# A change to a kernel

A Trainium2 kernel in raw Bass. Each change is traced through the code before it is run; then its result is given, and at the end why.

## The kernel

This version passes the check below. Parts that the changes do not touch are left out, as marked.

~~~python
from contextlib import ExitStack
import concourse.bass as bass
from concourse import mybir
F32 = mybir.dt.float32
F32R = mybir.dt.float32r
BF16 = mybir.dt.bfloat16
I32 = mybir.dt.int32
U8 = mybir.dt.uint8
ALU = mybir.AluOpType
ACT = mybir.ActivationFunctionType
AX = mybir.AxisListType.X
P = 128
def flamingo_gated_layer(nc, x, ctx_768, mask, g_xattn, g_ffn, ln_x_g, ln_x_b, ln_l_g, ln_l_b, qn_g, kn_g,
                         Wq, Wkv, Wlkv, Wo, bo, w_router, w1, b1, w2, b2, out):
    B, S, D = x.shape
    _, SC, DC = ctx_768.shape
    DH = qn_g.shape[0]
    H = Wq.shape[0] // DH
    NE = w_router.shape[1]
    HID = w1.shape[2]
    T = S // P
    NT = T + 1
    EC = D // P
    QK = 2 * H * DH
# ... lines 25 to 33 stand in the diff
    SAFE = 60.0
    TM = 256
    MH = TM // P
    NTOK = B * S
    REGION = NTOK + TM
    ROW = D + 2
    HC = HID // P
# ... lines 41 to 44 left out
    with persistent, nc.allow_non_contiguous_dma(reason="columns of parameters, a few bytes each"):
# ... lines 46 to 50 left out
        b1_raw = persistent.enter_context(nc.sbuf_tensor("b1_raw", [P, HC], F32))
        b2_raw = persistent.enter_context(nc.sbuf_tensor("b2_raw", [P, D], F32))
        w1_raw = persistent.enter_context(nc.sbuf_tensor("w1_raw", [P, EC, HID], F32))
        w2_raw = persistent.enter_context(nc.sbuf_tensor("w2_raw", [P, HC, D], F32))
        ident = persistent.enter_context(nc.sbuf_tensor("ident", [P, P], F32))
        with ExitStack() as ctx:
            def sb(name, shape, dt=F32):
                return ctx.enter_context(nc.sbuf_tensor(name, shape, dt))
            def sem(name):
                return ctx.enter_context(nc.semaphore(name))
# ... lines 61 to 66 left out
            router = sb("router", [P, EC, NE])
            tri = sb("tri", [P, P], BF16)
            ones = sb("ones", [P, P], BF16)
            gl = sb("gl", [P, EC])
            bl = sb("bl", [P, EC])
            gx = sb("gx", [P, 2])
            bx = sb("bx", [P, 2])
# ... lines 74 to 82 left out
            shift = sb("shift", [P, 1])
            minus_half = sb("minus_half", [P, 16])
# ... lines 85 to 90 left out
            mask_u8 = sb("mask_u8", [SC, 1], U8)
            mask_bias = sb("mask_bias", [SC, 1])
# ... lines 93 to 96 left out
            xn = sb("xn", [P, T, D])
            cn = sb("cn", [SC, 2 * P])
            xb = sb("xb", [P, T, D])
            lnf = sb("lnf", [P, 2, HALF])
            ln_hi = sb("ln_hi", [P, EC, S], F32R)
            ln_lo = sb("ln_lo", [P, EC, S], F32R)
            lc_hi = sb("lc_hi", [P, 2, P], F32R)
            lc_lo = sb("lc_lo", [P, 2, P], F32R)
            big = sb("big", [P, 2 * T * ROW])
            qk_sb = sb("qk_sb", [P, 3, QK])
            sq = sb("sq", [P, 2, QK])
# ... lines 108 to 110 left out
            qkd = sb("qkd", [P, 2, 2 * QK])
# ... lines 112 to 116 left out
            mv2 = sb("mv2", [P, T, 2])
            var2 = sb("var2", [P, T])
            rstd2 = sb("rstd2", [P, T])
            lg = sb("lg", [P, T, NE])
            lmax = sb("lmax", [P, T])
            lz = sb("lz", [P, T, NE])
            pe_ = sb("pe_", [P, T, NE])
# ... lines 124 to 131 left out
            chosen = sb("chosen", [P, T * NE], BF16)
            base = sb("base", [P, T + 1, NE])
            slot = sb("slot", [P, T, NE])
# ... lines 135 to 142 left out
            tile_id = sb("tile_id", [P, NTILES])
            begun = sb("begun", [P, NTILES, NE])
            jumped = sb("jumped", [P, NTILES, NE])
            row_f = sb("row_f", [P, NTILES])
# ... lines 147 to 157 stand in the diff
            wst_c = big[:, 2048:2048 + 4 * 2 * P].rearrange("p (b e) -> p b e", b=4)
            rows = [big[:, k * T * ROW:(k + 1) * T * ROW].rearrange("p (t r) -> p t r", t=T) for k in range(2)]
            psS = [ctx.enter_context(nc.psum_tensor(f"psS{i}", [P, S], F32)) for i in range(2)]
            psO = [ctx.enter_context(nc.psum_tensor(f"psO{i}", [P, S], F32)) for i in range(2)]
# ... lines 162 to 165 left out
            pool_const = sem("pool_const")
            dve_const = sem("dve_const")
# ... lines 168 to 171 left out
            seq_loaded = sem("seq_loaded")
# ... lines 173 to 176 left out
            xn_ready = sem("xn_ready")
            xb_ready = sem("xb_ready")
            mask_cut = sem("mask_cut")
            mask_ready = sem("mask_ready")
            xT_done = sem("xT_done")
            lnf_ready = sem("lnf_ready")
            ln_hi_ready = sem("ln_hi_ready")
            ln_ready = sem("ln_ready")
# ... lines 185 to 194 left out
            exp_done = sem("exp_done")
            av_done = sem("av_done")
            den_ready = sem("den_ready")
            o_read = sem("o_read")
            att_hi_ready = sem("att_hi_ready")
            att_ready = sem("att_ready")
            o_done = sem("o_done")
            x2_ready = sem("x2_ready")
            x2_stored = sem("x2_stored")
            st2_ready = sem("st2_ready")
            mv2_ready = sem("mv2_ready")
            var2_ready = sem("var2_ready")
            rstd2_ready = sem("rstd2_ready")
            y_ready = sem("y_ready")
            y2_ready = sem("y2_ready")
            yT_done = sem("yT_done")
            yT_ready = sem("yT_ready")
            logits_done = sem("logits_done")
            route = sem("route")
            ez_ready = sem("ez_ready")
            chosen_ready = sem("chosen_ready")
            rank_done = sem("rank_done")
            base_ready = sem("base_ready")
            plan_ready = sem("plan_ready")
            slots_ready = sem("slots_ready")
            scattered = sem("scattered")
            dump_zeroed = sem("dump_zeroed")
            zero_ready = sem("zero_ready")
            raw_loaded = sem("raw_loaded")
            passed = sem("passed")
            NCONST = 16
            NPOOL = 16
            ROUTE = 21
            block = ctx.enter_context(nc.Block())
            def load_sequence(sp, b):
                sp.dma_start(xr[:], x[bass.ds(b, 1)].rearrange("a (t p) d -> p (a t) d", p=P)).then_inc(seq_loaded, 16)
                sp.dma_start(cr[:], ctx_768[bass.ds(b, 1)].rearrange("a s d -> (a s) d")).then_inc(seq_loaded, 16)
                sp.dma_start(mask_u8[:], mask[bass.ds(b, 1)].rearrange("a s -> s a")).then_inc(seq_loaded, 16)
            def store_tokens(sp, b):
                sp.wait_ge(x2_ready, b * T + T)
                sp.dma_start(total[bass.ds(b * S, S)].rearrange("(t p) d -> p t d", p=P), xb[:]).then_inc(x2_stored, 16)
# ... lines 236 to 244 stand in the diff
                f = lambda o, n: o[:, n * HALF:(n + 1) * HALF]
                two = lambda a: a.rearrange("p (c n) -> p c n", c=2)
                yield f(psS[0], 0), w_hi[:, 0, 0:QK], w_lo[:, 0, 0:QK]
                yield f(psS[0], 1), w_hi[:, 1, 0:QK], w_lo[:, 1, 0:QK]
                yield two(f(psS[1], 0)), w_hi[:, :, QK:768], w_lo[:, :, QK:768]
                yield two(f(psS[1], 1)), wo_hi[:], wo_lo[:]
# ... lines 251 to 262 stand in the diff
                sp.dma_start(wst_l, Wlkv.rearrange("(b p) e -> p b e", p=P)).then_inc(weights_loaded, 16)
                sp.dma_start(wst_c[:, :, 0:DC], Wkv.rearrange("(b p) e -> p b e", p=P)).then_inc(weights_loaded, 16)
                sp.dma_start(wst_o, Wo.rearrange("(b p) e -> p b e", p=P)).then_inc(weights_loaded, 16)
                load_sequence(sp, 0)
                sp.wait_ge(pool_const, NPOOL)
                column = lambda v: v.rearrange("(d a) -> d a", a=1)
                wide = lambda v: v.rearrange("(a d) -> a d", a=1)
                for dst, src in (
# ... lines 271 to 273 left out
                    (qg[0:DH, :], column(qn_g)), (qg[DH:P, :], column(qn_g)),
                    (kg[0:DH, :], column(kn_g)), (kg[DH:P, :], column(kn_g)),
                    (qg_row[:], wide(qn_g).to_broadcast([P, DH])), (kg_row[:], wide(kn_g).to_broadcast([P, DH])),
                    (gate_raw[:, 0:1], wide(g_xattn).to_broadcast([P, 1])),
                    (gate_raw[:, 1:2], wide(g_ffn).to_broadcast([P, 1])),
                    (bo_row[:], wide(bo).to_broadcast([P, D])),
# ... lines 280 to 287 stand in the diff
                sp.dma_start(total[NTOK:NTOK + TM].rearrange("(t p) d -> p t d", p=P),
                             pad_rows[:, :, 0:D]).then_inc(dump_zeroed, 16)
                with sp.Fori(0, B - 1) as b:
                    sp.wait_ge(xn_ready, b * 3 + 3)
                    sp.sem_inc(passed, 1)
                    sp.wait_ge(xb_ready, b + 1)
# ... lines 294 to 300 stand in the diff
            @block.gpsimd
            def _(pool):
                pool.memset(ident[:], 0.0).then_inc(pool_const, 1)
                pool.memset(tri[:], 1.0).then_inc(pool_const, 1)
                pool.memset(ones[:], 1.0).then_inc(pool_const, 1)
                pool.memset(minus_half[:], -0.5).then_inc(pool_const, 1)
# ... lines 307 to 313 left out
                pool.wait_ge(pool_const, NPOOL)
                pool.affine_select(out=ident[:], in_=ident[:], compare_op=ALU.not_equal, fill=1.0, base=0,
                                   pattern=[[-1, P]], channel_multiplier=1).then_inc(ident_ready, 1)
                pool.affine_select(out=tri[:], in_=tri[:], compare_op=ALU.is_gt, fill=0.0, base=0,
                                   pattern=[[1, P]], channel_multiplier=-1).then_inc(ident_ready, 1)
                pool.iota(iota_i[:, 0:8], [[1, 8]], base=0, channel_multiplier=0).then_inc(iota_done, 1)
# ... lines 320 to 340 stand in the diff
                    for t in range(T):
                        for k in range(2):
# ... lines 343 to 351 stand in the diff
                act.activation(gate[:], gate_raw[:], ACT.Tanh).then_inc(gate_ready, 1)
# ... lines 353 to 359 stand in the diff
                        act.activation(hi, src, ACT.Copy).then_inc(ln_hi_ready, 1)
                    def read_projection(t):
                        act.wait_ge(proj_done, b * NT + (t + 1))
                        if t >= 3:
                            act.wait_ge(qkd_ready, b * NT + (t - 2))
# ... lines 365 to 377 left out
                    def heads_hi(t):
                        act.wait_ge(qkT_done, b * NT + (t + 1))
                        ps = psS[t % 2]
                        if t < T:
                            act.activation(Q1[:, :, t * P:(t + 1) * P], ps[:, 0:512].rearrange("p (h n) -> p h n", h=H),
                                           ACT.Copy, scale=gqk[:, 0:1])
                            act.activation(K1[:, :, t * P:(t + 1) * P], ps[:, 512:1024].rearrange("p (h n) -> p h n", h=H),
                                           ACT.Copy).then_inc(qk_hi_ready, 1)
# ... lines 386 to 400 stand in the diff
                        p = P if kt < T else SC
                        bias = shift[:, 0:1] if kt < T else mask_bias[:, 0:1]
                        act.wait_ge(s_done, b * NI + (i + 1))
# ... lines 404 to 420 stand in the diff
                dve.tensor_copy(expert_id[:], iota_i[:, 0:8])
                dve.tensor_copy(token_id[:], iota_i[:, 8:16])
                dve.tensor_copy(tile_id[:], tile_i[:])
                dve.tensor_scalar(region0[:], iota_i[:, 0:8], float(REGION), None, ALU.mult).then_inc(dve_const, 1)
# ... lines 425 to 435 left out
                dve.tensor_scalar(tbo[:], bo_row[:], gate[:, 0:1], None, ALU.mult).then_inc(dve_const, 1)
                dve.wait_ge(dve_const, 5)
                dve.tensor_scalar(shift[:], shift[:], -SCALE * DH, SAFE, ALU.mult, ALU.add).then_inc(dve_const, 1)
                dve.wait_ge(dve_const, 7)
                dve.tensor_scalar(shift[:], shift[:], 0.0, None, ALU.min).then_inc(dve_const, 1)
                dve.wait_ge(dve_const, 8)
# ... lines 442 to 453 stand in the diff
                        dve.bn_aggr(mv[:, t, :], stats[:, t, :])
                    dve.bn_aggr(mv[0:SC, T, :], stats[0:SC, T, :]).then_inc(mv_ready, 1)
# ... lines 456 to 464 stand in the diff
                    for t in range(T):
# ... lines 466 to 478 stand in the diff
                    def norm_lo(g):
                        dve.wait_ge(ln_hi_ready, b * GROUPS + (g + 1))
                        src, hi, lo = norm_group(g)
                        dve.tensor_tensor(lo, src, hi.bitcast(F32), ALU.subtract).then_inc(ln_ready, 1)
                    for g in range(GROUPS + 1):
                        if g < GROUPS:
# ... lines 485 to 490 stand in the diff
                        if t >= 2:
                            dve.wait_ge(rr_ready, b * NT + (t - 1))
                        dve.tensor_reduce(ss[0:p, t % 2, 0:n], sq[0:p, t % 2, 0:n * DH].rearrange("p (h d) -> p h d", d=DH),
                                          AX, ALU.add).then_inc(ss_ready, 1)
                        dve.wait_ge(ss_ready, b * NT + (t + 1))
                        dve.tensor_scalar(ssm[0:p, t % 2, 0:n], ss[0:p, t % 2, 0:n], 1.0 / DH, RMS_EPS * RMS_EPS, ALU.mult,
                                          ALU.max).then_inc(ssm_ready, 1)
                    def scale_heads(t):
# ... lines 499 to 502 left out
                        for k in range(2):
                            ins = dve.tensor_tensor(
# ... lines 505 to 508 left out
                    def heads_lo(t):
                        dve.wait_ge(qk_hi_ready, b * NT + (t + 1))
                        ps = psS[t % 2]
                        if t < T:
                            cols = slice(t * P, (t + 1) * P)
# ... lines 514 to 517 left out
                            dve.tensor_tensor(K2[:, :, cols], ps[0:DH, 512:1024].rearrange("p (h n) -> p h n", h=H),
                                              K1[0:DH, :, cols].bitcast(F32), ALU.subtract).then_inc(qk_ready, 1)
                        else:
                            dve.tensor_tensor(K2[:, :, S:S + SC], ps[0:DH, 512:512 + H * SC].rearrange("p (h n) -> p h n", h=H),
                                              K1[0:DH, :, S:S + SC].bitcast(F32), ALU.subtract).then_inc(qk_ready, 1)
                    for t in range(NT + 2):
                        if t < NT:
# ... lines 525 to 551 stand in the diff
                    for t in range(T):
                        ins = dve.bn_aggr(mv2[:, t, :], st2[:, t, :])
# ... lines 554 to 563 stand in the diff
                        ins.then_inc(route, 1)
                        dve.wait_ge(route, b * ROUTE + step[0])
# ... lines 566 to 572 stand in the diff
                    then_step(dve.tensor_reduce(psum_[:], pe_[:], AX, ALU.add))
                    then_step(dve.reciprocal(psum_[:], psum_[:]))
                    then_step(dve.tensor_tensor(prob[:], pe_[:], wide(psum_[:]), ALU.mult))
                    p_now = prob
                    for k in range(2):
                        then_step(dve.tensor_reduce(top[:, k, :], p_now[:], AX, ALU.max))
# ... lines 579 to 587 left out
                    dve.tensor_tensor(chosen[:].rearrange("p (t e) -> p t e", t=T), hot[:, 0], hot[:, 1],
                                      ALU.add).then_inc(chosen_ready, 1)
                    for k in range(2):
                        dve.tensor_scalar(rows[k][:, :, D:D + 1].rearrange("p t a -> p (t a)"), token_id[:], 0.0, None, ALU.add)
                        ins = dve.tensor_scalar(rows[k][:, :, D + 1:D + 2].rearrange("p t a -> p (t a)"), top[:, k, :], gate[:, 1:2],
                                                None, ALU.mult)
                    then_step(ins)
# ... lines 595 to 604 stand in the diff
                    dve.wait_ge(base_ready, b * (T + 2) + T + 1)
                    dve.tensor_copy(base[:, 0, :], base[:, T, :]).then_inc(base_ready, 1)
                    dve.tensor_copy(slot_i[:], slot_f[:]).then_inc(slots_ready, 1)
# ... lines 608 to 613 stand in the diff
                    ins.then_inc(plan_ready, 1)
                    dve.wait_ge(plan_ready, plan_step[0])
                wide_t = lambda a: a.unsqueeze(1).to_broadcast([P, NTILES, NE])
                wide_e = lambda a: a.unsqueeze(2).to_broadcast([P, NTILES, NE])
                count = base[:, 0, :]
                dve.tensor_tensor(pad_at[:], count, region0[:], ALU.add)
# ... lines 620 to 639 left out
            def _(pe):
# ... lines 641 to 649 left out
                for n, (ps, col, src, g) in enumerate(turned):
                    ins = pe.transpose(ps[:, col:col + P], src, ident[:])
                    if n + 1 == len(turned) or turned[n + 1][3] != g:
                        ins.then_inc(wT_done, 1)
                pe.wait_ge(w_ready, GROUPS_W)
                def passes(o, parts):
# ... lines 656 to 666 stand in the diff
                            for t in range(HT):
# ... lines 668 to 676 stand in the diff
                        if t < T:
                            cols = slice(t * P, (t + 1) * P)
                            pairs = lambda f: [p for c in range(EC) for p in (
                                (ln_hi[:, c, cols], w_hi[:, c, f]), (ln_hi[:, c, cols], w_lo[:, c, f]),
                                (ln_lo[:, c, cols], w_hi[:, c, f]))]
# ... lines 682 to 687 left out
                    def turn_heads(t):
# ... lines 689 to 694 left out
                        for j in range(n):
                            col = (j if t < T else H) * P if t < T else HALF + j * SC
                            ins = pe.transpose(psS[t % 2][:, col:col + p], qkd[0:p, t % 2, j * P:(j + 1) * P], ident[0:p, 0:p])
                        ins.then_inc(qkT_done, 1)
                    for t in range(NT + 2):
                        if t < NT:
# ... lines 701 to 706 stand in the diff
                            pe.wait_ge(exp_done, b * NI + (i - 1))
                        keys = slice(kt * P, (kt + 1) * P)
                        for n in range(2):
                            pe.matmul(psS[i % 2][:, n * HALF:(n + 1) * HALF], K1[:, h, keys], Q1[:, h, n * HALF:(n + 1) * HALF],
                                      start=True, stop=False)
                        for n in range(2):
                            ins = pe.matmul(psS[i % 2][:, n * HALF:(n + 1) * HALF], K2[:, h, keys],
                                            Q1[0:DH, h, n * HALF:(n + 1) * HALF], start=False, stop=True)
                        ins.then_inc(s_done, 1)
                    def values(i):
# ... lines 717 to 723 stand in the diff
                                            pr[i % NP_RING][0:p, n * HALF:(n + 1) * HALF], start=(kt == 0), stop=(kt == KT - 1))
                        ins.then_inc(av_done, 1)
                    pe.wait_ge(qk_ready, b * NT + NT)
# ... lines 727 to 757 stand in the diff
    NE, D, HID = w1.shape
    EC, HC = D // P, HID // P
    MH, ROW = pad_rows.shape[1:]
# ... lines 761 to 765 left out
    w1_raw, w2_raw, b1_raw, b2_raw = raw
    NTILES = tile_row.shape[1]
    with ExitStack() as ctx:
        def sb(name, shape, dt=F32):
            return ctx.enter_context(nc.sbuf_tensor(name, shape, dt))
        def sem(name):
            return ctx.enter_context(nc.semaphore(name))
# ... lines 773 to 790 left out
        psX = ctx.enter_context(nc.psum_tensor("psX", [P, EC, TM], F32))
        psY = [ctx.enter_context(nc.psum_tensor(f"psY{i}", [P, 512], F32)) for i in range(MH)]
# ... lines 793 to 795 left out
        xT_done = sem("xT_done2")
# ... lines 797 to 800 left out
        raw_loaded = sem("raw_loaded2")
# ... lines 802 to 812 left out
        y_ready = sem("y_ready2")
# ... lines 814 to 816 left out
        passed = sem("passed2")
# ... lines 818 to 908 left out
        def _(dve):
# ... lines 910 to 918 left out
            def cut(parts, first, ready):
                for k, (raw, hi, lo) in enumerate(parts):
                    dve.wait_ge(w_hi_ready, first + (k + 1))
                    ins = dve.tensor_tensor(lo, raw, hi.bitcast(F32), ALU.subtract)
# ... lines 923 to 1028 left out
~~~

## The check

Each version is built for the chip and then run in the instruction-level simulator with its race detector on. The run must end, and the outputs must be finite and agree with the reference within bounds. A version can fail by a data race, a semaphore race, a deadlock, NaN or inf, wrong values, a read of memory that it has not written, or a refusal by the build. The simulator fills memory that was never written with NaN and refuses most reads of bytes that still belong to an earlier tile. The race detector takes semaphore waits and drains, with what follows from them, as order. Queue order serves between TensorE's matmuls and transposes, except in the row-tile case below; on another engine it does not order a compute instruction's write after an earlier compute instruction's read, whatever the distance. It also counts as data races, when nothing orders them, two engines on one PSUM bank and 32-partition quadrant, reads included; two matmuls from different row tiles of one tiling mode into one bank and quadrant; and two Pool instructions in which different Q7 cores both read or both write the same 16 partitions, the cores being counted from each operand's start partition. A wait on an engine's compute instruction covers its earlier compute instructions. Most reads of SBUF or PSUM bytes last written under another tensor's name are refused, padding included.

## Change 1, to the kernel above

~~~diff
--- before.py
+++ after.py
@@ -25,9 +25,11 @@
     HALF = S // 2
     HT = T // 2
     GROUPS_W = 6
-    GROUPS = 2 + 2 * EC
+    LATENT_GROUPS = 2 * EC
+    GROUPS = LATENT_GROUPS + 2
     KT = NT
     NI = H * KT
+    OUT_SLOTS = 3
     NP_RING = 3
     EPS, RMS_EPS = 1e-5, 1e-8
     SCALE = float(DH) ** -0.5
@@ -147,11 +149,10 @@
             expert_f = sb("expert_f", [P, NTILES])
             last_f = sb("last_f", [P, NTILES])
             att_hi, att_lo = ln_hi, ln_lo
-            pr = [xn[:, 0:HT, :].rearrange("p t d -> p (t d)"), xn[:, HT:T, :].rearrange("p t d -> p (t d)"),
-                  sq[:].rearrange("p t d -> p (t d)")]
+            pr = [w1_raw[:, 0, :], w1_raw[:, 1, :], sq[:].rearrange("p t d -> p (t d)")]
             den = lnf[:].rearrange("p t d -> p (t d)")
             attf = qkd
-            yT = qkd
+            yT = w2_raw[:].rearrange("p c d -> p (c d)").rearrange("p (c s) -> p c s", c=EC)
             wst_q = big[:, 0:512].rearrange("p (b e) -> p b e", b=2)
             wst_l = big[:, 512:1536].rearrange("p (b e) -> p b e", b=4)
             wst_o = big[:, 1536:2048].rearrange("p (b e) -> p b e", b=2)
@@ -236,9 +237,10 @@
             def value_slots(t, p):
                 return Vt[0:p, t, :].rearrange("p (i s d) -> p i s d", i=2, s=4)[:, :, 0:4:3, :]
             def norm_group(g):
-                if g < 2:
-                    return lnf[:, g % 2, 0:SC], lc_hi[:, g, 0:SC], lc_lo[:, g, 0:SC]
-                hb, c = divmod(g - 2, EC)
+                if g >= LATENT_GROUPS:
+                    c = g - LATENT_GROUPS
+                    return lnf[:, g % 2, 0:SC], lc_hi[:, c, 0:SC], lc_lo[:, c, 0:SC]
+                hb, c = divmod(g, EC)
                 cols = slice(hb * HALF, (hb + 1) * HALF)
                 return lnf[:, g % 2, :], ln_hi[:, c, cols], ln_lo[:, c, cols]
             def weight_groups():
@@ -251,12 +253,13 @@
                 yield f(psO[0], 0), wc_hi[:, 0, :], wc_lo[:, 0, :]
                 yield f(psO[0], 1), wc_hi[:, 1, :], wc_lo[:, 1, :]
             def norm_psum(g):
-                if g < 2:
-                    return psO[0][:, g * HALF:g * HALF + SC]
-                hb, c = divmod(g - 2, EC)
+                if g >= LATENT_GROUPS:
+                    return psO[1][:, (g - LATENT_GROUPS) * HALF:(g - LATENT_GROUPS) * HALF + SC]
+                hb, c = divmod(g, EC)
                 return psS[hb][:, c * HALF:(c + 1) * HALF]
             def out_psum(t):
-                return psS[(t % 4) // 2][:, (t % 2) * HALF:(t % 2) * HALF + D]
+                n = t % OUT_SLOTS
+                return psO[n // 2][:, (n % 2) * HALF:(n % 2) * HALF + D]
             @block.sync
             def _(sp):
                 sp.dma_start(wst_q, Wq.rearrange("(b p) e -> p b e", p=P)).then_inc(weights_loaded, 16)
@@ -280,8 +283,6 @@
                     (router[:], w_router.rearrange("(c p) e -> p c e", p=P)),
                 ):
                     sp.dma_start(dst, src).then_inc(consts_loaded, 16)
-                sp.dma_start(w1_raw[:], w1[0].rearrange("(c p) h -> p c h", p=P)).then_inc(raw_loaded, 16)
-                sp.dma_start(w2_raw[:], w2[0].rearrange("(c p) d -> p c d", p=P)).then_inc(raw_loaded, 16)
                 sp.dma_start(b1_raw[:], b1[0].rearrange("(c p) -> p c", p=P)).then_inc(raw_loaded, 16)
                 sp.dma_start(b2_raw[:], b2[0:1].to_broadcast([P, D])).then_inc(raw_loaded, 16)
                 sp.wait_ge(zero_ready, 1)
@@ -294,7 +295,11 @@
                     sp.wait_ge(mask_ready, b + 1)
                     load_sequence(sp, b + 1)
                     store_tokens(sp, b)
+                sp.wait_ge(av_done, B * NI)
+                sp.dma_start(w1_raw[:], w1[0].rearrange("(c p) h -> p c h", p=P)).then_inc(raw_loaded, 16)
                 store_tokens(sp, B - 1)
+                sp.wait_ge(logits_done, B)
+                sp.dma_start(w2_raw[:], w2[0].rearrange("(c p) d -> p c d", p=P)).then_inc(raw_loaded, 16)
                 sp.wait_ge(x2_stored, 16 * B)
                 sp.wait_ge(dump_zeroed, 16)
                 sp.wait_ge(raw_loaded, 64)
@@ -320,21 +325,20 @@
                 pool.iota(iota_i[:, 8:16], [[P, 8]], base=0, channel_multiplier=1).then_inc(iota_done, 1)
                 pool.iota(tile_i[:], [[1, NTILES]], base=0, channel_multiplier=0).then_inc(iota_done, 1)
                 pool.engine_nop().then_inc(zero_ready, 1)
-                with pool.Fori(0, B) as b:
+                def norm_root(b):
                     pool.wait_ge(var_ready, b + 1)
                     pool.tensor_tensor(rstd[:], var_in[:], minus_half[:, 0:NT], ALU.pow).then_inc(rstd_ready, 1)
+                def head_roots(b):
                     for t in range(NT):
                         n = 8 if t < T else H
                         p = P if t < T else SC
                         pool.wait_ge(ssm_ready, b * NT + (t + 1))
                         pool.tensor_tensor(rr[0:p, t % 2, 0:n], ssm[0:p, t % 2, 0:n], minus_half[0:p, 0:n],
                                            ALU.pow).then_inc(rr_ready, 1)
-                    pool.wait_ge(dve_const, 6)
-                    pool.wait_ge(seq_loaded, b * 48 + 48)
+                def residual(b):
                     pool.tensor_tensor(xb[:], xr[:], tbo[:].unsqueeze(1).to_broadcast([P, T, D]),
                                        ALU.add).then_inc(xb_ready, 1)
-                    pool.wait_ge(var2_ready, b + 1)
-                    pool.tensor_tensor(rstd2[:], var2[:], minus_half[:, 0:T], ALU.pow).then_inc(rstd2_ready, 1)
+                def scatter(b):
                     pool.wait_ge(slots_ready, b + 1)
                     pool.wait_ge(y2_ready, b + 1)
                     pool.sem_inc(passed, 1)
@@ -343,9 +347,30 @@
                             pool.indirect_dma_start(routed, bass.IndirectOffsetOnAxis(ap=slot_i[:, k, t:t + 1], axis=0),
                                                     rows[k][:, t, :], None,
                                                     bounds_check=NE * REGION - 1).then_inc(scattered, 16)
-                    pool.wait_ge(scattered, b * (32 * T) + 32 * T)
-                    pool.wait_ge(x2_stored, b * 16 + 16)
+                def second_root(b):
+                    pool.wait_ge(var2_ready, b + 1)
+                    pool.tensor_tensor(rstd2[:], var2[:], minus_half[:, 0:T], ALU.pow).then_inc(rstd2_ready, 1)
+                norm_root(0)
+                head_roots(0)
+                pool.wait_ge(dve_const, 6)
+                pool.wait_ge(seq_loaded, 48)
+                residual(0)
+                norm_root(1)
+                with pool.Fori(1, B) as b:
+                    second_root(b - 1)
+                    head_roots(b)
+                    pool.wait_ge(x2_stored, b * 16)
+                    pool.wait_ge(y_ready, b * T)
                     pool.sem_inc(passed, 1)
+                    residual(b)
+                    scatter(b - 1)
+                    with pool.If(b < B - 1):
+                        norm_root(b + 1)
+                    pool.wait_ge(scattered, b * (32 * T))
+                    pool.sem_inc(passed, 1)
+                second_root(B - 1)
+                scatter(B - 1)
+                pool.wait_ge(scattered, B * (32 * T))
             @block.scalar
             def _(act):
                 act.wait_ge(consts_loaded, 16 * NCONST)
@@ -353,7 +378,8 @@
                 for g, (src, dst, _) in enumerate(weight_groups()):
                     act.wait_ge(wT_done, g + 1)
                     act.activation(dst, src, ACT.Copy).then_inc(w_hi_ready, 1)
-                with act.Fori(0, B) as b:
+                act.wait_ge(dve_const, 6)
+                def front(b, with_router):
                     for g in range(GROUPS):
                         act.wait_ge(lnf_ready, b * GROUPS + (g + 1))
                         src, hi, _ = norm_group(g)
@@ -386,15 +412,30 @@
                         else:
                             act.activation(K1[:, :, S:S + SC], ps[:, 512:512 + H * SC].rearrange("p (h n) -> p h n", h=H),
                                            ACT.Copy).then_inc(qk_hi_ready, 1)
-                    act.wait_ge(dve_const, 6)
                     for t in range(NT + 2):
                         if t < NT:
                             read_projection(t)
                         if t >= 2:
                             heads_hi(t - 2)
+                    if with_router:
+                        turned_rows(b - 1)
+                def turned_rows(b):
+                    for hb in range(2):
+                        act.wait_ge(yT_done, b * 2 + (hb + 1))
+                        act.activation(yT[:, :, hb * HALF:(hb + 1) * HALF],
+                                       psO[1 - hb][:].rearrange("p (c n) -> p c n", c=EC), ACT.Copy).then_inc(yT_ready, 1)
+                def router_exp(b):
+                    act.wait_ge(route, b * ROUTE + 3)
+                    act.activation(pe_[:], lz[:], ACT.Exp).then_inc(ez_ready, 1)
+                def second_rows(b):
+                    act.wait_ge(y_ready, b * T + T)
+                    act.activation(rows[1][:, :, 0:D], rows[0][:, :, 0:D], ACT.Copy).then_inc(y2_ready, 1)
+                def attention(b, with_router):
                     def attention_hi(c):
-                        act.wait_ge(o_read, b * H + 2 * (c + 1))
-                        act.activation(att_hi[:, c, :], attf[:, c, :], ACT.Copy).then_inc(att_hi_ready, 1)
+                        for n in range(2):
+                            act.wait_ge(o_read, b * 2 * H + (4 * c + 3 + n))
+                            cols = slice(n * HALF, (n + 1) * HALF)
+                            act.activation(att_hi[:, c, cols], attf[:, c, cols], ACT.Copy).then_inc(att_hi_ready, 1)
                     act.wait_ge(mask_ready, b + 1)
                     for i in range(NI):
                         h, kt = divmod(i, KT)
@@ -404,17 +445,21 @@
                         if i >= NP_RING:
                             act.wait_ge(av_done, b * NI + (i - NP_RING + 1))
                         act.activation(pr[i % NP_RING][0:p, :], psS[i % 2][0:p, :], ACT.Exp, bias=bias).then_inc(exp_done, 1)
+                        if with_router and i == 3:
+                            router_exp(b - 1)
+                        if with_router and i == 5:
+                            second_rows(b - 1)
                         if kt == 4 and h == 2:
                             attention_hi(0)
                     attention_hi(1)
-                    for hb in range(2):
-                        act.wait_ge(yT_done, b * 2 + (hb + 1))
-                        act.activation(yT[:, :, hb * HALF:(hb + 1) * HALF],
-                                       psO[hb][:].rearrange("p (c n) -> p c n", c=EC), ACT.Copy).then_inc(yT_ready, 1)
-                    act.wait_ge(route, b * ROUTE + 3)
-                    act.activation(pe_[:], lz[:], ACT.Exp).then_inc(ez_ready, 1)
-                    act.wait_ge(y_ready, b * T + T)
-                    act.activation(rows[1][:, :, 0:D], rows[0][:, :, 0:D], ACT.Copy).then_inc(y2_ready, 1)
+                front(0, False)
+                attention(0, False)
+                with act.Fori(1, B) as b:
+                    front(b, True)
+                    attention(b, True)
+                turned_rows(B - 1)
+                router_exp(B - 1)
+                second_rows(B - 1)
             @block.vector
             def _(dve):
                 dve.wait_ge(iota_done, 3)
@@ -442,12 +487,12 @@
                 for g, (src, hi, lo) in enumerate(weight_groups()):
                     dve.wait_ge(w_hi_ready, g + 1)
                     dve.tensor_tensor(lo, src, hi.bitcast(F32), ALU.subtract).then_inc(w_ready, 1)
-                with dve.Fori(0, B) as b:
+                dve.wait_ge(pool_const, NPOOL)
+                def norm(b):
                     dve.wait_ge(seq_loaded, b * 48 + 48)
                     dve.bn_stats(stats[0:SC, T, :], cr[:])
                     for t in range(T):
                         dve.bn_stats(stats[:, t, :], xr[:, t, :]).then_inc(stat_ready, 1)
-                    dve.wait_ge(pool_const, NPOOL)
                     dve.wait_ge(stat_ready, b * T + T)
                     dve.sem_inc(passed, 1)
                     for t in range(T):
@@ -456,9 +501,6 @@
                     dve.wait_ge(mv_ready, b + 1)
                     dve.tensor_scalar(var_in[:, 0:T], mv[:, 0:T, 1], 1.0 + EPS, EPS * EPS, ALU.mult, ALU.add)
                     dve.tensor_scalar(var_in[0:SC, T:NT], mv[0:SC, T, 1:2], EPS, None, ALU.add).then_inc(var_ready, 1)
-                    dve.tensor_scalar(mask_bias[:], mask_u8[:], 3e38, -3e38, ALU.mult, ALU.add).then_inc(mask_cut, 1)
-                    dve.wait_ge(mask_cut, b + 1)
-                    dve.tensor_tensor(mask_bias[:], mask_bias[:], shift[0:SC, :], ALU.min).then_inc(mask_ready, 1)
                     dve.wait_ge(rstd_ready, b + 1)
                     dve.tensor_scalar(cn[:, 0:DC], cr[:], mv[0:SC, T, 0:1], rstd[0:SC, T:NT], ALU.subtract,
                                       ALU.mult).then_inc(xn_ready, 1)
@@ -466,13 +508,20 @@
                         ins = dve.tensor_scalar(xn[:, t, :], xr[:, t, :], mv[:, t, 0:1], rstd[:, t:t + 1], ALU.subtract, ALU.mult)
                         if t % HT == HT - 1:
                             ins.then_inc(xn_ready, 1)
+                def affine(b, first=False):
+                    if not first:
+                        dve.wait_ge(exp_done, b * NI)
+                        dve.sem_inc(passed, 1)
+                    dve.tensor_scalar(mask_bias[:], mask_u8[:], 3e38, -3e38, ALU.mult, ALU.add).then_inc(mask_cut, 1)
+                    dve.wait_ge(mask_cut, b + 1)
+                    dve.tensor_tensor(mask_bias[:], mask_bias[:], shift[0:SC, :], ALU.min).then_inc(mask_ready, 1)
                     def norm_affine(g):
                         dve.wait_ge(xT_done, b * GROUPS + (g + 1))
                         if g >= 2:
                             dve.wait_ge(ln_hi_ready, b * GROUPS + (g - 1))
                             dve.wait_ge(ln_ready, b * GROUPS + (g - 1))
-                        ga, be = (gx, bx) if g < 2 else (gl, bl)
-                        c = g if g < 2 else (g - 2) % EC
+                        ga, be = (gl, bl) if g < LATENT_GROUPS else (gx, bx)
+                        c = g % EC if g < LATENT_GROUPS else g - LATENT_GROUPS
                         dst, _, _ = norm_group(g)
                         dve.tensor_scalar(dst, norm_psum(g), ga[:, c:c + 1], be[:, c:c + 1], ALU.mult,
                                           ALU.add).then_inc(lnf_ready, 1)
@@ -485,6 +534,7 @@
                             norm_affine(g)
                         if g >= 1:
                             norm_lo(g - 1)
+                def front(b, rows_of_last):
                     def mean_squares(t):
                         p, n = (P, 8) if t < T else (SC, H)
                         dve.wait_ge(proj_read, b * NT + (t + 1))
@@ -525,27 +575,48 @@
                             mean_squares(t)
                         if 1 <= t <= NT:
                             scale_heads(t - 1)
+                        if rows_of_last and 1 <= t <= T:
+                            normed_row(b - 1, t - 1)
                         if t >= 2:
                             heads_lo(t - 2)
+                def attention(b, following):
+                    def denominators(h, n):
+                        d0 = DH if h % 2 == 0 else 0
+                        cols = slice(n * HALF, (n + 1) * HALF)
+                        dve.reciprocal(den[DH - d0:P - d0, cols], psO[h % 2][d0:d0 + DH, cols]).then_inc(den_ready, 1)
+                    def quotients(h, n):
+                        v0 = 0 if h % 2 == 0 else DH
+                        cols = slice(n * HALF, (n + 1) * HALF)
+                        dve.wait_ge(den_ready, b * 2 * H + (2 * h + n + 1))
+                        dve.tensor_tensor(attf[v0:v0 + DH, h // 2, cols], psO[h % 2][v0:v0 + DH, cols], den[v0:v0 + DH, cols],
+                                          ALU.mult).then_inc(o_read, 1)
+                    def attention_lo(c, n):
+                        cols = slice(n * HALF, (n + 1) * HALF)
+                        dve.wait_ge(att_hi_ready, b * 2 * EC + (2 * c + n + 1))
+                        dve.tensor_tensor(att_lo[:, c, cols], attf[:, c, cols], att_hi[:, c, cols].bitcast(F32),
+                                          ALU.subtract).then_inc(att_ready, 1)
                     for h in range(H):
-                        v0 = 0 if h % 2 == 0 else DH
-                        d0 = DH - v0
                         dve.wait_ge(av_done, b * NI + KT * (h + 1))
-                        dve.reciprocal(den[v0:v0 + DH, :], psO[h % 2][d0:d0 + DH, :]).then_inc(den_ready, 1)
-                        dve.wait_ge(den_ready, b * H + (h + 1))
-                        dve.tensor_tensor(attf[v0:v0 + DH, h // 2, :], psO[h % 2][v0:v0 + DH, :], den[v0:v0 + DH, :],
-                                          ALU.mult).then_inc(o_read, 1)
+                        denominators(h, 0)
+                        quotients(h, 0)
+                        denominators(h, 1)
                         if h % 2 == 1:
-                            c = h // 2
-                            dve.wait_ge(att_hi_ready, b * EC + (c + 1))
-                            dve.tensor_tensor(att_lo[:, c, :], attf[:, c, :], att_hi[:, c, :].bitcast(F32),
-                                              ALU.subtract).then_inc(att_ready, 1)
+                            attention_lo(h // 2, 0)
+                        quotients(h, 1)
+                        if h % 2 == 1:
+                            attention_lo(h // 2, 1)
+                        if h == 1:
+                            following()
+                def residuals(b):
                     dve.wait_ge(xb_ready, b + 1)
                     for t in range(T):
                         dve.wait_ge(o_done, b * T + (t + 1))
                         dve.scalar_tensor_tensor(out=xb[:, t, :], in0=out_psum(t), scalar=gate[:, 0:1], in1=xb[:, t, :],
                                                  op0=ALU.mult, op1=ALU.add).then_inc(x2_ready, 1)
-                        dve.wait_ge(x2_ready, b * T + (t + 1))
+                def second_stats(b):
+                    dve.wait_ge(x2_ready, b * T + T)
+                    dve.sem_inc(passed, 1)
+                    for t in range(T):
                         dve.bn_stats(st2[:, t, :], xb[:, t, :]).then_inc(st2_ready, 1)
                     dve.wait_ge(st2_ready, b * T + T)
                     dve.sem_inc(passed, 1)
@@ -554,10 +625,12 @@
                     ins.then_inc(mv2_ready, 1)
                     dve.wait_ge(mv2_ready, b + 1)
                     dve.tensor_scalar(var2[:], mv2[:, :, 1], EPS, None, ALU.add).then_inc(var2_ready, 1)
-                    dve.wait_ge(rstd2_ready, b + 1)
-                    for t in range(T):
-                        dve.tensor_scalar(rows[0][:, t, 0:D], xb[:, t, :], mv2[:, t, 0:1], rstd2[:, t:t + 1], ALU.subtract,
-                                          ALU.mult).then_inc(y_ready, 1)
+                def normed_row(b, t):
+                    if t == 0:
+                        dve.wait_ge(rstd2_ready, b + 1)
+                    dve.tensor_scalar(rows[0][:, t, 0:D], xb[:, t, :], mv2[:, t, 0:1], rstd2[:, t:t + 1], ALU.subtract,
+                                      ALU.mult).then_inc(y_ready, 1)
+                def router_steps(b):
                     step = [0]
                     def then_step(ins):
                         step[0] += 1
@@ -566,7 +639,7 @@
                     wide = lambda a: a.unsqueeze(2).to_broadcast([P, T, NE])
                     experts = expert_id[:].unsqueeze(1).to_broadcast([P, T, NE])
                     dve.wait_ge(logits_done, b + 1)
-                    then_step(dve.tensor_copy(lg[:], psS[0][:, 0:T * NE].rearrange("p (t e) -> p t e", t=T)))
+                    then_step(dve.tensor_copy(lg[:], psO[1][:, 0:T * NE].rearrange("p (t e) -> p t e", t=T)))
                     then_step(dve.tensor_reduce(lmax[:], lg[:], AX, ALU.max))
                     then_step(dve.tensor_tensor(lz[:], lg[:], wide(lmax[:]), ALU.subtract))
                     dve.wait_ge(ez_ready, b + 1)
@@ -595,10 +668,10 @@
                     dve.tensor_scalar(token_id[:], token_id[:], float(S), None, ALU.add)
                     dve.wait_ge(rank_done, b + 1)
                     for t in range(T):
-                        dve.tensor_tensor(base[:, t + 1, :], base[:, t, :], psS[1][:, HALF + t * NE:HALF + (t + 1) * NE],
+                        dve.tensor_tensor(base[:, t + 1, :], base[:, t, :], psO[1][:, HALF + t * NE:HALF + (t + 1) * NE],
                                           ALU.add).then_inc(base_ready, 1)
                         dve.wait_ge(base_ready, b * (T + 2) + (t + 1))
-                    then_step(dve.tensor_tensor(slot[:], psS[1][:, 0:T * NE].rearrange("p (t e) -> p t e", t=T), base[:, 0:T, :], ALU.add))
+                    then_step(dve.tensor_tensor(slot[:], psO[1][:, 0:T * NE].rearrange("p (t e) -> p t e", t=T), base[:, 0:T, :], ALU.add))
                     then_step(dve.tensor_tensor(slot[:], slot[:], region0[:].unsqueeze(1).to_broadcast([P, T, NE]), ALU.add))
                     then_step(dve.tensor_tensor(slot_hot[:], hot[:], slot[:].unsqueeze(1).to_broadcast([P, 2, T, NE]), ALU.mult))
                     dve.tensor_reduce(slot_f[:], slot_hot[:], AX, ALU.add).then_inc(base_ready, 1)
@@ -608,6 +681,25 @@
                     assert step[0] == ROUTE, step[0]
                     dve.wait_ge(base_ready, b * (T + 2) + T + 2)
                     dve.sem_inc(passed, 1)
+                norm(0)
+                affine(0, first=True)
+                front(0, False)
+                attention(0, lambda: norm(1))
+                with dve.Fori(1, B) as b:
+                    residuals(b - 1)
+                    affine(b)
+                    second_stats(b - 1)
+                    front(b, True)
+                    router_steps(b - 1)
+                    def following():
+                        with dve.If(b < B - 1):
+                            norm(b + 1)
+                    attention(b, following)
+                residuals(B - 1)
+                second_stats(B - 1)
+                for t in range(T):
+                    normed_row(B - 1, t)
+                router_steps(B - 1)
                 plan_step = [0]
                 def then_plan(ins):
                     plan_step[0] += 1
@@ -656,11 +748,10 @@
                     for n, (l, r) in enumerate(parts):
                         ins = pe.matmul(o, l, r, start=(n == 0), stop=(n == len(parts) - 1))
                     return ins
-                with pe.Fori(0, B) as b:
-                    pe.wait_ge(xn_ready, b * 3 + 1)
-                    pe.sem_inc(passed, 1)
-                    pe.transpose(psO[0][:, 0:SC], cn[:, 0:P], ident[0:SC, 0:SC]).then_inc(xT_done, 1)
-                    pe.transpose(psO[0][:, HALF:HALF + SC], cn[:, P:2 * P], ident[0:SC, 0:SC]).then_inc(xT_done, 1)
+                def turn_latents(b, first=False):
+                    if not first:
+                        pe.wait_ge(exp_done, b * NI)
+                        pe.sem_inc(passed, 1)
                     for hb in range(2):
                         pe.wait_ge(xn_ready, b * 3 + (hb + 2))
                         for c in range(EC):
@@ -668,9 +759,19 @@
                                 ins = pe.transpose(psS[hb][:, c * HALF + t * P:c * HALF + (t + 1) * P],
                                                    xn[:, hb * HT + t, c * P:(c + 1) * P], ident[:])
                             ins.then_inc(xT_done, 1)
+                def front(b, with_router):
+                    pe.wait_ge(xn_ready, b * 3 + 1)
+                    pe.sem_inc(passed, 1)
+                    if with_router:
+                        pe.wait_ge(x2_ready, b * T)
+                        pe.sem_inc(passed, 1)
+                    pe.transpose(psO[1][:, 0:SC], cn[:, 0:P], ident[0:SC, 0:SC]).then_inc(xT_done, 1)
+                    pe.transpose(psO[1][:, HALF:HALF + SC], cn[:, P:2 * P], ident[0:SC, 0:SC]).then_inc(xT_done, 1)
                     def project(t):
-                        if t in (0, HT):
-                            pe.wait_ge(ln_ready, b * GROUPS + (4 if t == 0 else 6))
+                        if t in (0, HT, T):
+                            pe.wait_ge(ln_ready, b * GROUPS + EC * (t // HT + 1))
+                        if t == 1:
+                            pe.wait_ge(lnf_ready, b * GROUPS + GROUPS)
                         if t >= 2:
                             pe.wait_ge(proj_read, b * NT + (t - 1))
                         o = psO[t % 2]
@@ -701,6 +802,26 @@
                             project(t)
                         if t >= 2:
                             turn_heads(t - 2)
+                        if with_router and t >= NT:
+                            turn_rows(b - 1, t - NT)
+                def turn_rows(b, hb):
+                    pe.wait_ge(y_ready, b * T + HT * (hb + 1))
+                    for c in range(EC):
+                        for t in range(HT):
+                            ins = pe.transpose(psO[1 - hb][:, c * HALF + t * P:c * HALF + (t + 1) * P],
+                                               rows[0][:, hb * HT + t, c * P:(c + 1) * P], ident[:])
+                    ins.then_inc(yT_done, 1)
+                def logits(b):
+                    for t in range(T):
+                        if t % HT == 0:
+                            pe.wait_ge(yT_ready, b * 2 + (t // HT + 1))
+                        ins = passes(psO[1][:, t * NE:(t + 1) * NE], [(yT[:, c, t * P:(t + 1) * P], router[:, c, :]) for c in range(EC)])
+                    ins.then_inc(logits_done, 1)
+                def ranks(b):
+                    pe.wait_ge(chosen_ready, b + 1)
+                    pe.matmul(psO[1][:, 0:T * NE], tri[:], chosen[:], start=True, stop=True)
+                    pe.matmul(psO[1][:, HALF:HALF + T * NE], ones[:], chosen[:], start=True, stop=True).then_inc(rank_done, 1)
+                def attention(b, with_router):
                     def scores(i):
                         h, kt = divmod(i, KT)
                         if i >= 2:
@@ -717,7 +838,7 @@
                         h, kt = divmod(i, KT)
                         pe.wait_ge(exp_done, b * NI + (i + 1))
                         if kt == 0 and h >= 2:
-                            pe.wait_ge(o_read, b * H + (h - 1))
+                            pe.wait_ge(o_read, b * 2 * H + 2 * (h - 1))
                         p = P if kt < T else SC
                         for n in range(2):
                             ins = pe.matmul(psO[h % 2][:, n * HALF:(n + 1) * HALF], Vt[0:p, kt, h * P:(h + 1) * P],
@@ -727,31 +848,39 @@
                     for i in range(NI + 1):
                         if i < NI:
                             scores(i)
+                        if with_router and i == 1:
+                            logits(b - 1)
+                        if with_router and i == 5:
+                            ranks(b - 1)
+                        if with_router and i == KT + 1:
+                            pe.wait_ge(slots_ready, b)
+                            pe.sem_inc(passed, 1)
                         if i >= 1:
                             values(i - 1)
-                    pe.wait_ge(att_ready, b * EC + EC)
+                def project_out(b):
                     for t in range(T):
-                        if t >= 4:
-                            pe.wait_ge(x2_ready, b * T + (t - 3))
+                        if t in (0, HT):
+                            pe.wait_ge(att_ready, b * 2 * EC + (2 * EC - 1 + t // HT))
+                        if t >= OUT_SLOTS:
+                            pe.wait_ge(x2_ready, b * T + (t - OUT_SLOTS + 1))
                         cols = slice(t * P, (t + 1) * P)
                         passes(out_psum(t), [p for c in range(EC) for p in (
                             (att_hi[:, c, cols], wo_hi[:, c, :]), (att_hi[:, c, cols], wo_lo[:, c, :]),
                             (att_lo[:, c, cols], wo_hi[:, c, :]))]).then_inc(o_done, 1)
-                    for hb in range(2):
-                        pe.wait_ge(y_ready, b * T + HT * (hb + 1))
-                        for c in range(EC):
-                            for t in range(HT):
-                                ins = pe.transpose(psO[hb][:, c * HALF + t * P:c * HALF + (t + 1) * P],
-                                                   rows[0][:, hb * HT + t, c * P:(c + 1) * P], ident[:])
-                        ins.then_inc(yT_done, 1)
-                    for t in range(T):
-                        pe.wait_ge(yT_ready, b * 2 + (t // HT + 1))
-                        ins = passes(psS[0][:, t * NE:(t + 1) * NE], [(yT[:, c, t * P:(t + 1) * P], router[:, c, :]) for c in range(EC)])
-                    ins.then_inc(logits_done, 1)
-                    pe.wait_ge(chosen_ready, b + 1)
-                    pe.matmul(psS[1][:, 0:T * NE], tri[:], chosen[:], start=True, stop=True)
-                    pe.matmul(psS[1][:, HALF:HALF + T * NE], ones[:], chosen[:], start=True, stop=True).then_inc(rank_done, 1)
-                    pe.wait_ge(slots_ready, b + 1)
+                turn_latents(0, first=True)
+                front(0, False)
+                attention(0, False)
+                with pe.Fori(1, B) as b:
+                    turn_latents(b)
+                    project_out(b - 1)
+                    front(b, True)
+                    attention(b, True)
+                project_out(B - 1)
+                for hb in range(2):
+                    pe.wait_ge(x2_ready, B * T)
+                    turn_rows(B - 1, hb)
+                logits(B - 1)
+                ranks(B - 1)
         experts_phase(nc, (pad_at, tile_row, tile_expert, tile_last), pad_rows, ident, (w1_raw, w2_raw, b1_raw, b2_raw),
                       w1, b1, w2, b2, routed, total, out)
 def experts_phase(nc, plan, pad_rows, ident, raw, w1, b1, w2, b2, routed, total, out):
~~~

### Trace

1. Hunks in order.
- Constants: GROUPS is now LATENT_GROUPS + 2, so the context groups come last; OUT_SLOTS = 3.
- Views: `pr[0]` and `pr[1]` move from xn to w1_raw, yT from qkd to w2_raw.
- PSUM: context transposes go to psO[1]; out_psum uses three psO banks.
- SP: the w1 and w2 loads move behind the loop.
- Pool, ACT, DVE, PE: loops become software pipelines; attention quotients split into halves; logits and ranks move to psO[1].

2. Shapes. D=256, EC=2, S=1024, T=8, HALF=512, H=4, DH=64, KT=9 and NI=36 fit the printed slices. psS and psO take 2 banks per tensor, 8 in all. The views need HID=1024: w1_raw[:,0,:] is then 1024 wide and w2_raw holds 2048 = 2×1024 values. The value of HID is not printed. Both views are F32, and SBUF does not grow.

3. Do the raw loads overwrite live data? SP waits `av_done, B * NI` before w1, so all probability reads and their Exp writes are over. It waits `logits_done, B` before w2, so every yT read is over. raw_loaded still collects 4×16 = 64. The tensor names match the later readers.

4. Is sq, which is `pr[2]`, overwritten early by front(b)? ACT's projection reads follow proj_done, from a PE instruction after all values of b-1. The same wait covers `pr[0]`, `pr[1]`, K1, Q1 and Vt. Within a batch, i=3 waits av_done 1.

5. att_hi is ln_hi. Is it rewritten for b while project_out(b-1) reads it? DVE residuals(b-1) waits for all 8 o_done before affine(b) issues lnf_ready, and ACT writes ln_hi only after lnf_ready. That chain also runs back through att_ready, covering last quotients' reads of den (lnf) and attention_lo's reads of qkd.

6. Half-head counts. quotients(h,n) makes o_read 2h+n+1. attention_hi needs head 2c+1, hence 4c+3+n: 3, 4, 7, 8. Values for h=2 wait for 2, h=3 for 4, each the previous user's second half. den at h=2 rewrites partitions 0:64 read at h=0. DVE queue order would not suffice, but its av_done wait is on PE work that waited o_read 2.

7. Does attention_lo(0,0) block? DVE waits att_hi_ready 1, issued by ACT at i=22. ACT needs av_done 20, and PE's h=2 values need only o_read 2. ACT's first half needs o_read 3, already issued; its second needs 4, which follows attention_lo(0,0). No cycle.

8. project_out banks. t=0 waits att_ready 3, i.e. attention_lo(1,0). quotients(3,1) may still read psO[1] half 1, but slots 0, 1, 2 are psO[0] halves 0, 1 and psO[1] half 0. denominators(3,0), quotients(3,0) and denominators(3,1) precede that increment. t=3 reuses slot 0 after x2_ready 1; t=7 reuses slot 1 after x2_ready 5. No bank is shared.

9. Front banks. turn_latents writes psS after exp_done b*36. Context transposes enter psO[1] after x2_ready b*8. project(1) waits lnf_ready 6, so both context reads are over. Waits on ln_ready are 2, 4, 6 at t=0, 4, 8, and the context is the last pair. norm_affine(4) uses lnf slot 0 after both counters reach 3, and norm_affine(5) slot 1 after 4.

10. turn_rows(hb=0) writes psO[1] at t=9, last used by project(7). Is ACT's read finished? DVE's mean_squares(7) waits proj_read 8 and feeds ssm, rr and qkd in turn; turn_heads(7) consumes qkd, its exact wait being left out. hb=1 uses psO[0] at t=10, after turn_heads(8), by the same chain. On that reading both are covered.

11. Logits at i=1 write psO[1]. yT_ready for hb=0 closes ACT's read of it, and the t=4 wait closes ACT's read of psO[0] before values(0). Ranks at i=5 follow chosen_ready, after DVE copied lg. values(9), the first write for h=1, comes at i=10 after `slots_ready, b`. DVE's rank reads have ended.

12. Router deadlock test at b=1. PE logits at i=1; ACT router_exp after exp 3, whose scores(3) and values(0) are already issued. DVE then produces chosen; PE ranks at i=5 has issued scores(5), and ACT second_rows needs only values(2) and y_ready. Every wait has an earlier producer.

13. Pipeline at h==1: norm(b+1) waits seq_loaded. SP needs xb_ready b+1, and Pool issues residual(b) before scatter(b-1). residual(b) needs store b-1, issued in SP's previous trip after residuals(b-1). norm_root(b+1) then follows scatter(b-1), whose y2_ready comes at ACT i=5. On the last trip DVE and Pool both skip, so the counts agree.

14. Early norm hazards. xn and cn for b+1 are written after DVE waited all six xT_done of b. mv's old readers are covered by the same transposes, stats by mv_ready, rstd by the next var_ready. mask_bias waits exp_done b*36; mask_u8 is reloaded only after mask_ready.

15. xb and rows. Pool rewrites xb after x2_stored and y_ready b*8, covering the store, the statistics and normed rows. rows and slot_i are rewritten after rstd2_ready, which Pool issues after `scattered` of the batch before and y2_ready. mv2 and rstd2 follow y_ready. Does residual(b) see xr loaded? Pool's ssm_ready wait descends from DVE's seq_loaded wait.

16. Tail: turn_rows(B-1) waits x2_ready B*T, so the three output banks are read. ROUTE steps keep their number. New operands keep legal engines: ACT and DVE read PSUM, Pool does not.

17. Weighing: no fault remains on the printed lines. The riskiest access is PE entering psO[1] bank half 0 while quotients(3,1) reads half 1, closed by `OUT_SLOTS = 3` and the att_ready count. Residual risk is in left-out waits and the If blocks. The forecast is a pass.

Verdict before the run: it passes the check (chance of passing: 80 in 100).

### Result

The version passed the check.

## Why change 1 passed

A near version failed with a data race:

~~~text
PsumBankConflict: PSUM bank conflict (core 0): PE WRITE(psO1) and the earlier DVE READ(psO1) both use PSUM bank 7, partitions 64-95, and nothing orders them: the earlier instruction is DVE instruction #161 and engine PE is only synchronized with DVE instructions through #160.
Prior Instruction I-1209 : DVE TensorTensor wait:S[den_ready]>=8 out=[dt.float32@qkd_set+132608:[[2048, 64], [1, 512]]] in=[dt.float32@psO1_set+66048:[[1024, 64], [1, 512]], dt.float32@lnf_set+66048:[[1024, 64], [1, 512]]] op=AluOpType.mult  update:S[o_read]++1
[cut]
~~~

From that version to this one:

~~~diff
--- before.py
+++ after.py
@@ -30,4 +30,5 @@
     KT = NT
     NI = H * KT
+    OUT_SLOTS = 3
     NP_RING = 3
     EPS, RMS_EPS = 1e-5, 1e-8
@@ -258,5 +259,6 @@
                 return psS[hb][:, c * HALF:(c + 1) * HALF]
             def out_psum(t):
-                return psO[(t % 4) // 2][:, (t % 2) * HALF:(t % 2) * HALF + D]
+                n = t % OUT_SLOTS
+                return psO[n // 2][:, (n % 2) * HALF:(n % 2) * HALF + D]
             @block.sync
             def _(sp):
@@ -860,6 +862,6 @@
                         if t in (0, HT):
                             pe.wait_ge(att_ready, b * 2 * EC + (2 * EC - 1 + t // HT))
-                        if t >= 4:
-                            pe.wait_ge(x2_ready, b * T + (t - 3))
+                        if t >= OUT_SLOTS:
+                            pe.wait_ge(x2_ready, b * T + (t - OUT_SLOTS + 1))
                         cols = slice(t * P, (t + 1) * P)
                         passes(out_psum(t), [p for c in range(EC) for p in (
~~~

The easiest place to break is the hand-over of psO[1] from attention to `project_out`. For T=8 and EC=2, `pe.wait_ge(att_ready, ...)` at t=0 asks for 3 in the first batch. `attention_lo(1, 0)` makes that increment, and DVE issues it before `quotients(3, 1)`, which still reads the second half of psO[1], partitions 64 to 127. `n = t % OUT_SLOTS` keeps PE off that half: t=0, 1, 2 take psO[0] half 0, psO[0] half 1 and psO[1] half 0, and t=3 returns to slot 0 after `x2_ready` 1. The fourth half is never an output slot. The context transposes enter it only after `pe.wait_ge(x2_ready, b * T)`, which follows the quotients.

In the near version `(t % 4) // 2` sends t=3 to psO[1] half 1, and `if t >= 4` gives it no further wait. The `att_ready` wait for 4 stands only at t=4. The message shows this: the prior read waits `den_ready` >= 8, which is 2*3+1+1, so it is `quotients(3, 1)`, #161. PE is synchronized through #160, by the printed order `attention_lo(1, 0)`. The printed part of the message does not name the PE instruction, but bank 7 is psO[1] half 1, and between the `att_ready` waits for 3 and for 4 only the t=3 matmuls write there.

The deciding rule is in the check and the PSUM page: two engines on one bank and quadrant need an order, reads included.

The trace in hindsight. The forecast was right. Step 8 decided it: `att_ready` 3 precedes `quotients(3, 1)`, and slots 0, 1, 2 plus the return at t=3 avoid the half still being read. Step 17 names the same place, and the near version's message confirms it. Recounted: `o_read` 3, 4, 7, 8; `av_done` 20 at i=22; `x2_ready` 1 and 5; `ln_ready` 2, 4, 6. Step 10 rests on a left-out wait in `turn_heads`, and step 2 on HID=1024, which is not printed. The pass settles both doubts for the simulator, along with the If blocks. The chip was not run.

To carry over. When a semaphore wait is split so that a consumer starts before the producer's last half, list the PSUM banks the consumer writes before its next wait, and check that none is still read by an instruction issued after the awaited increment.
